# A change to a kernel

A Trainium2 kernel in raw Bass. Each change is traced through the code before it is run; then its result is given, and at the end why.

## The inputs

From the reference program:

~~~python
kernel_name = 'mk_adaln_attn_ffn_d1_seqx_r8_3f3c92'
~~~

The reference program's inputs, by name, type and shape:

~~~text
x: float32 [8, 128, 512]
itok_B_3_7: int32 [8]
itok_B_0_2: int32 [8]
L0_cond_weight: float32 [8, 512, 512]
L0_attn_Wq: float32 [512, 512]
L0_attn_Wk: float32 [512, 128]
L0_attn_Wv: float32 [512, 128]
L0_attn_Wo: float32 [512, 512]
L0_attn_cos: float32 [512, 16]
L0_attn_sin: float32 [512, 16]
L0_cond2_W: float32 [512, 512]
L0_cond2_lora_A: float32 [5, 512, 32]
L0_cond2_lora_B_w: float32 [512, 32]
L0_ffn_W_base: float32 [512, 512]
L0_ffn_b_base: float32 [512]
L0_ffn_W_router: float32 [8, 512]
L0_ffn_A: float32 [8, 16, 512]
L0_ffn_B: float32 [8, 512, 16]
~~~

## The kernel

This version passes the check below. Parts that the changes do not touch are left out, as marked.

~~~python
from contextlib import ExitStack
import concourse.bass as bass
from concourse import mybir
ALU = mybir.AluOpType
ACT = mybir.ActivationFunctionType
AX_X = mybir.AxisListType.X
AX_XY = mybir.AxisListType.XY
F32 = mybir.dt.float32
F32R = mybir.dt.float32r
U32 = mybir.dt.uint32
I32 = mybir.dt.int32
BF16 = mybir.dt.bfloat16
P = 128
MASKED = -3.0e38
def build_program(nc, x, x_t, cond_ids, lora_ids, cond_w_t, w_q, w_kv, w_o, cos, sin, w2, lora_a, lora_b,
                  base_t, base_bias, router_t, experts_a_t, experts_b, out):
    BATCH, T, D = x.shape
    assert T == P
    KT = D // P
    HD = cos.shape[1]
    KV = w_kv.shape[1] // 2
    GROUPS = KV // HD
    PER = D // KV
    HEADS = GROUPS * PER
    PAIRS = GROUPS // 2
    TILE = 2 * HD
    assert KV == P and TILE == 32 and PAIRS == 4 and PER == 4
    EXPERTS = router_t.shape[1]
    RANK = experts_a_t.shape[1] // EXPERTS
    LR = lora_a.shape[2]
    GATES = EXPERTS + EXPERTS * RANK
    NCOND, NLORA = cond_w_t.shape[0], lora_a.shape[0]
    QK = D + KV
    QKV = D + 2 * KV
    FFN = GATES + D
    HALF = FFN // 2
    LEFT = D - HALF
    SCORE_SCALE = float(HD) ** -0.5
    LORA_SCALE = 16 / 32
    MOE_SCALE = 32 / 16
    with ExitStack() as ctx:
        def sb(name, shape, dt=F32):
            return ctx.enter_context(nc.sbuf_tensor(name, shape, dt))
        def sem(name):
            return ctx.enter_context(nc.semaphore(name))
        assert P // LR == 4
        LOW_X, LOW_B, LOW_A = 1, 2, 3
        class Pair:
            def __init__(self, hi, lo):
                self.hi, self.lo = hi, lo
        def pair(name, shape):
            return Pair(sb(name + "_hi", shape, F32R), sb(name + "_lo", shape, F32R))
        bank = [ctx.enter_context(nc.psum_tensor(f"bank{i}", [P, 512], F32)) for i in range(8)]
        s_ps = bank[0:4]
        c_ps, d_ps, x_ps, y_ps = bank[4:8]
        SIDE = slice(D - P, D)
# ... lines 57 to 65 left out
        def part(at, size):
            return shared[:, at:at + KT * size].rearrange("p (k n) -> p k n", k=KT)
# ... lines 68 to 172 left out
        low_done, low_hi, low_lo = sem("low_done"), sem("low_hi"), sem("low_lo")
        gates_done, gating, top_exped, x_base_added, hidden_ready = (
            sem("gates_done"), sem("gating"), sem("top_exped"), sem("x_base_added"), sem("hidden_ready"))
        ht_done, ht_hi, ht_lo, ffn_done, out_ready = (sem("ht_done"), sem("ht_hi"), sem("ht_lo"), sem("ffn_done"),
                                                      sem("out_ready"))
        FUSED = 2 * (KT + 1)
# ... lines 179 to 181 left out
        max_ps = lambda t: d_ps if t == LAST else c_ps
        left_ps = lambda r: s_ps[2] if r == LAST else c_ps
        base_ps = lambda r: s_ps[0] if r == LAST else c_ps
        right_ps = lambda r: s_ps[3] if r == LAST else x_ps
        fused_cols = (slice(0, HALF), slice(HALF, FFN))
        fused_ps = lambda n: (c_ps if n % 2 and n < 8 else x_ps)[:, 0:HALF]
# ... lines 188 to 190 left out
        LAST = BATCH - 1
        ROUNDS = range(1, LAST - 1)
# ... lines 193 to 209 left out
            def load_batch(b):
                n = sp.value_load(ids[0:1, b + BATCH:b + BATCH + 1], min_val=0, max_val=NLORA - 1)
                if b > 0:
                    sp.wait_ge(a_lo, b)
                sp.dma_start(a_raw[:, :, :], lora_a[bass.ds(n, 1), :, :].rearrange("a (k p) r -> p (a k) r", p=P)
                             ).then_inc(a_in, 16)
                if b > 0:
                    sp.wait_ge(x1_ready, b)
                sp.dma_start(x_nat[:, :], x[b:b + 1, :, :].rearrange("a s d -> s (a d)")).then_inc(x_in, 16)
            def store(q):
                sp.wait_ge(out_ready, q + 1)
                sp.dma_start(out[q:q + 1, :, :].rearrange("a s d -> s (a d)"), out_sb[:, :]).then_inc(out_free, 16)
# ... lines 222 to 246 left out
            def later_weights():
                sp.dma_start(bias_row[:, :], base_bias.partition_broadcast(P)).then_inc(bias_in, 16)
                sp.dma_start(stage_c[:, :], experts_b).then_inc(b_in, 16)
                sp.wait_ge(w2_lo, KT)
                sp.dma_start(stage_b[:, :].rearrange("p (k n) -> p k n", k=KT),
                             w_o.rearrange("(k p) n -> p k n", p=P)).then_inc(o_in, 16)
# ... lines 253 to 299 left out
            def split_xt(g):
                pool.wait_ge(xt_hi, g + 1)
                pool.tensor_tensor(xt.lo[:, :, :], xt_raw[:, :, :], f32(xt.hi[:, :, :]), ALU.subtract
                                   ).then_inc(xt_lo, 1)
            def split_condition(g, k):
                pool.wait_ge(cond_hi, KT * g + k + 1)
                pool.tensor_tensor(cond_w.lo[:, k, :], cond_raw[:, k, :], f32(cond_w.hi[:, k, :]), ALU.subtract
                                   ).then_inc(cond_lo, 1)
            def split_output():
                for k in range(KT):
                    pool.wait_ge(o_hi, k + 1)
                    pool.tensor_tensor(o_w.lo[:, k, :], stage_b[:, k * D:(k + 1) * D], f32(o_w.hi[:, k, :]),
                                       ALU.subtract).then_inc(o_lo, 1)
            def split_experts():
                pool.wait_ge(b_hi, 1)
                pool.tensor_tensor(moe_b.lo, stage_c[:, :], f32(moe_b.hi), ALU.subtract).then_inc(b_lo, 1)
            def split_a(b):
                pool.wait_ge(a_hi, b + 1)
                pool.tensor_tensor(lora_aws(b)[:, :, LOW_A, :], a_raw[:, :, :], f32(lora_aws(b)[:, :, 0, :]), ALU.subtract
                                   ).then_inc(a_lo, 1)
            def add_rotated(f, multiplied, at, w):
                pool.wait_ge(multiplied, f + 1)
                pool.tensor_tensor(qk[:, at:at + w], rope_a[:, at:at + w], rope_b[:, at:at + w], ALU.add
                                   ).then_inc(qk_ready, 1)
            def add_bias(r):
                if r == 0:
                    pool.wait_ge(bias_in, 16)
                pool.wait_ge(x1_ready, r + 1)
                if 0 < r < LAST:
                    pool.wait_ge(out_ready, r)
                pool.tensor_tensor(x1_biases(r), x1[:, :], bias_row[:, :], ALU.add).then_inc(x1b_ready, 1)
# ... lines 331 to 369 left out
        def _(act):
            def copy(out, in_, scale=1.0):
                return nc.scalar.activation(out, in_, ACT.Copy, scale=scale)
            def split_xt(g):
                act.wait_ge(xt_in, 16 * (g + 1))
                copy(flat(xt.hi), flat(xt_raw)).then_inc(xt_hi, 1)
            def split_condition(g, ks):
                for k in ks:
                    if g == 0:
                        act.wait_ge(cond_first_in[k], 16)
                    else:
                        act.wait_ge(cond_in, 16 * g)
                    copy(cond_w.hi[:, k, :], cond_raw[:, k, :]).then_inc(cond_hi, 1)
            def split_qkv(k):
                act.wait_ge(qkv_in[k], 32)
                copy(qkv_w.hi[:, k, :], stage_a[:, k * QKV:(k + 1) * QKV]).then_inc(qkv_hi, 1)
            def split_rank():
                act.wait_ge(lb_in, 16)
                copy(lora_bw.hi[:, :, :, :], four_times(lora_b_raw)).then_inc(lb_hi, 1)
            def split_second(k):
                act.wait_ge(w2_in[k], 16)
                copy(w2_w.hi[:, k, :], stage_b[:, k * D:(k + 1) * D]).then_inc(w2_hi, 1)
            def split_ffn(k):
                act.wait_ge(ffn_in, 32)
                act.wait_ge(base_in[k], 16)
                copy(ffn_w.hi[:, k, :], stage_d[:, k * FFN:(k + 1) * FFN]).then_inc(ffn_hi, 1)
            def split_fused(n):
                act.wait_ge(fused, n + 1)
                to = lora_g[:, fused_cols[n % 2]] if n < 2 else fused_w.hi[:, n // 2 - 1, fused_cols[n % 2]]
                copy(to, fused_ps(n)).then_inc(fused_hi, 1)
            def split_output():
                act.wait_ge(o_in, 16)
                act.wait_ge(fused, FUSED)
                for k in range(KT):
                    copy(o_w.hi[:, k, :], stage_b[:, k * D:(k + 1) * D]).then_inc(o_hi, 1)
                act.wait_ge(b_in, 16)
                copy(moe_b.hi, stage_c[:, :]).then_inc(b_hi, 1)
            def split_a(b):
                act.wait_ge(a_in, 16 * (b + 1))
                copy(lora_aws(b)[:, :, 0:LOW_A, :], a_raw[:, :, :].unsqueeze(2).broadcast_to([P, KT, LOW_A, LR])
                     ).then_inc(a_hi, 1)
            def exp_top(q):
                act.wait_ge(gating, 6 * q + 4)
                nc.scalar.activation(top_exp[:, :], top_less[:, :], ACT.Exp).then_inc(top_exped, 1)
            def copy_c(f):
                act.wait_ge(c_done, f + 1)
                copy(turn[:, :], y_ps[:, :]).then_inc(c_copied, 1)
            def split_hidden(q):
                act.wait_ge(ht_done, q + 1)
                copy(hidden_t.hi, hidden_ps(q)[:, SIDE]).then_inc(ht_hi, 1)
            def split_c(f):
                act.wait_ge(ct_done, f + 1)
                copy(flat(c_t.hi), y_ps[:, :]).then_inc(ct_hi, 1)
            def spread_maxima(t):
                if t > 0:
                    act.wait_ge(scored_t, 8 * t)
                act.wait_ge(max_t, t + 1)
                for p in range(PER):
                    last = copy(max_rows[:, p, :], max_ps(t)[:, SIDE], own_p[:, p:p + 1])
                last.then_inc(max_spread, 1)
            def split_context(r):
                act.wait_ge(ctx_normed, r + 1)
                copy(flat(ctx_t.hi), ctx_n[:, :]).then_inc(ctx_hi, 1)
            def copy_v(f):
                act.wait_ge(kv_done, f + 1)
                if f == 0:
                    act.wait_ge(zeroed, 9)
                v = d_ps[:, KV:2 * KV].rearrange("s (j e d) -> s j e d", e=2, d=HD)
                for e in range(2):
                    copy(v_ones[f % 2][e][:, :, 0, :], v[:, :, e, :]).then_inc(v_ready, 1)
            def split_qk(f):
                act.wait_ge(qkt_done, f + 1)
                if f == 0:
                    act.wait_ge(owns_made, 3)
                for e in range(2):
                    copy(k_pad[f % 2].hi[:, e, :], d_ps[:, SIDE], own_e[:, e:e + 1]).then_inc(k_hi, 1)
                copy(flat(q_t[f % 2].hi), y_ps[:, :], SCORE_SCALE).then_inc(q_hi, 1)
            def exp_scores(t, e):
                if t == 0:
                    act.wait_ge((qkv_lo, ffn_lo)[e], KT)
                if t > 0:
                    act.wait_ge(ctx_done, 2 * t - 1 + e)
                for j in range(PAIRS):
                    act.wait_ge(scored_t, 8 * t + PAIRS * e + j + 1)
                    nc.scalar.activation(probs_t[e][j], s_ps[j][:, :], ACT.Exp).then_inc(exped, 1)
            def split_x1(r):
                act.wait_ge(x1t_done, r + 1)
                copy(flat(x1_ts(r).hi), attn_ps(r)[:, :]).then_inc(x1t_hi, 1)
            def split_low(r):
                act.wait_ge(low_done, r + 1)
                copy(low_ts(r), d_ps[:, 0:P], LORA_SCALE).then_inc(low_hi, 1)
            split_rank()
            split_xt(0)
            for k in range(KT):
                split_ffn(k)
            split_condition(0, range(KT))
            split_fused(0)
            split_second(0)
            split_second(1)
            copy_c(0)
            split_second(2)
            split_second(3)
            split_fused(1)
            split_c(0)
            split_qkv(0)
            split_qkv(1)
            split_fused(2)
            split_qkv(2)
            split_fused(3)
            split_qkv(3)
            split_fused(4)
            split_condition(1, range(2))
            copy_v(0)
            split_condition(1, range(2, KT))
            split_fused(5)
            split_xt(1)
            split_fused(6)
            split_qk(0)
            split_fused(7)
            copy_c(1)
            split_c(1)
            split_condition(2, range(KT))
            split_xt(2)
            copy_v(1)
            spread_maxima(0)
            exp_scores(0, 0)
            split_qk(1)
            split_fused(8)
            exp_scores(0, 1)
            split_fused(9)
            split_a(0)
            split_output()
            for t in ROUNDS:
                f, r, q, g = t + 1, t - 1, t - 2, t + 2
                prep = batch(f) and batch(g)
                if batch(q):
                    exp_top(q)
                if batch(f):
                    copy_c(f)
                if batch(q):
                    split_hidden(q)
                if batch(f):
                    split_c(f)
                if prep:
                    split_condition(g, range(KT))
                    split_xt(g)
                if batch(f):
                    copy_v(f)
                if batch(t):
                    spread_maxima(t)
                if batch(r):
                    split_context(r)
                if batch(t):
                    exp_scores(t, 0)
                if batch(f):
                    split_qk(f)
                if batch(r):
                    split_x1(r)
                if batch(t):
                    exp_scores(t, 1)
                if batch(r):
                    split_low(r)
                if batch(t):
                    split_a(t)
            b, c, d = LAST - 2, LAST - 1, LAST
            exp_top(b - 1)
            copy_c(d)
            split_hidden(b - 1)
            split_c(d)
            copy_v(d)
            spread_maxima(c)
            split_context(b)
            exp_scores(c, 0)
            split_qk(d)
            split_x1(b)
            exp_scores(c, 1)
            split_low(b)
            split_a(c)
            exp_top(b)
            spread_maxima(d)
            exp_scores(d, 0)
            split_context(c)
            exp_scores(d, 1)
            split_hidden(b)
            split_a(d)
            split_x1(c)
            split_context(d)
            split_low(c)
            split_x1(d)
            split_low(d)
            exp_top(c)
            split_hidden(c)
            exp_top(d)
            split_hidden(d)
        @block.vector
        def _(dve):
            def low_of(lo, value, hi):
                return nc.vector.tensor_tensor(lo, value, f32(hi), ALU.subtract)
            def owns():
                dve.wait_ge(tables_made, 1)
                nc.vector.tensor_reduce(own_e[:, :], ident[:, :].rearrange("r (j e d) -> r e j d", e=2, d=HD), AX_XY,
                                        ALU.add).then_inc(owns_made, 1)
                nc.vector.tensor_reduce(own_p[:, :], ident[:, :].rearrange("r (a p e) -> r p a e", p=PER, e=2), AX_XY,
                                        ALU.add).then_inc(owns_made, 1)
                nc.vector.tensor_reduce(own_max[:, :],
                                        ident[:, :].rearrange("r (j i e) -> r e j i", i=TILE // 2, e=2)
                                        [:, :, :, 0:2 * PER], AX_XY, ALU.add).then_inc(owns_made, 1)
                dve.wait_ge(owns_made, 3)
                for e in range(2):
                    nc.vector.tensor_copy(pick_max[e][:, :], own_max[:, e:e + 1].broadcast_to([P, P])
                                          ).then_inc(owns_made, 1)
                dve.wait_ge(tables_made, 2 + PAIRS)
                nc.vector.tensor_copy(ident_b[:, :], ident[:, :]).then_inc(owns_made, 1)
                nc.vector.tensor_copy(later_b[:, :, :], later[:, :, :]).then_inc(owns_made, 1)
            def split_condition(k):
                dve.wait_ge(cond_hi, k + 1)
                low_of(cond_w.lo[:, k, :], cond_raw[:, k, :], cond_w.hi[:, k, :]).then_inc(cond_lo_first, 1)
            def split_qkv(k):
                dve.wait_ge(qkv_hi, k + 1)
                low_of(qkv_w.lo[:, k, :], stage_a[:, k * QKV:(k + 1) * QKV], qkv_w.hi[:, k, :]).then_inc(qkv_lo, 1)
            def sign_sin():
                dve.wait_ge(tables_in, 32)
                nc.vector.tensor_scalar(rope_sin[:, 0:HD // 2], rope_sin[:, 0:HD // 2], -1.0, None, ALU.mult
                                        ).then_inc(sin_signed, 1)
            def split_rank():
                dve.wait_ge(lb_hi, 1)
                low_of(lora_bw.lo[:, :, :, :], four_times(lora_b_raw), lora_bw.hi[:, :, :, :]).then_inc(lb_lo, 1)
            def split_second(k):
                dve.wait_ge(w2_hi, k + 1)
                low_of(w2_w.lo[:, k, :], stage_b[:, k * D:(k + 1) * D], w2_w.hi[:, k, :]).then_inc(w2_lo, 1)
            def split_ffn(k):
                dve.wait_ge(ffn_hi, k + 1)
                low_of(ffn_w.lo[:, k, :], stage_d[:, k * FFN:(k + 1) * FFN], ffn_w.hi[:, k, :]).then_inc(ffn_lo, 1)
            def split_fused(n):
                dve.wait_ge(fused_hi, n + 1)
                cols = fused_cols[n % 2]
                if n < 2:
                    rows = slice(LOW_B * LR, (LOW_B + 1) * LR)
                    low_of(lora_g[rows, cols], fused_ps(n)[rows, :], lora_g[rows, cols]).then_inc(fused_lo, 1)
                else:
                    low_of(fused_w.lo[:, n // 2 - 1, cols], fused_ps(n), fused_w.hi[:, n // 2 - 1, cols]
                           ).then_inc(fused_lo, 1)
            def maxima(t, p):
                dve.wait_ge(scored, PER * t + (2 if p < 2 else PER))
                if t > 0 or p > 1:
                    dve.wait_ge(maxed, HEADS * t + 2 * PAIRS * (p - 1))
                nc.vector.memset(waited[0:1, p:p + 1], 0.0)
                for j in range(PAIRS):
                    for e in range(2):
                        at = (p % 2) * 2 * P + e * P
                        nc.vector.tensor_tensor_reduce(thrown[:, p % 2, j, e, :], s_ps[j][:, at:at + P], causal[:, :], -1.0,
                                                       -MASKED, ALU.add, ALU.min,
                                                       neg_max[:, j, 2 * p + e:2 * p + e + 1]).then_inc(maxed, 1)
            def split_maxima(t):
                if t > 0:
                    dve.wait_ge(max_t, t)
                dve.wait_ge(maxed, HEADS * (t + 1))
                nc.vector.tensor_copy(max_cols[:, :, 0, :].bitcast(F32R), neg_max[:, :, :]).then_inc(max_split, 1)
                dve.wait_ge(max_split, 2 * t + 1)
                nc.vector.tensor_tensor(max_cols[:, :, 1, :], neg_max[:, :, :], max_cols[:, :, 0, :], ALU.subtract
                                        ).then_inc(max_split, 1)
            def turn_context(r, e):
                dve.wait_ge(ctx_done, 2 * r + e + 1)
                if r > 0:
                    dve.wait_ge(ctx_scaled, 2 * r - 1 + e)
                nc.vector.transpose(turned[e][:, :, :, :].rearrange("q b s d -> q (b s d)"), ctx_ps(r, e)[:, :]
                                    ).then_inc(ctx_turned, 1)
            def scale_context(r, e):
                dve.wait_ge(ctx_turned, 2 * r + e + 1)
                nc.vector.reciprocal(inv_sum[:, e, :], turned[e][:, :, 1, 0]).then_inc(inverted, 1)
                dve.wait_ge(inverted, 2 * r + e + 1)
                if r > 0:
                    dve.wait_ge(ctx_normed, r)
                nc.vector.tensor_tensor(scaled[:, :, e, :], turned[e][:, :, 0, :],
                                        inv_sum[:, e, :].unsqueeze(2).broadcast_to([P, D // TILE, HD]), ALU.mult
                                        ).then_inc(ctx_scaled, 1)
            def turn_back(r):
                dve.wait_ge(ctx_scaled, 2 * (r + 1))
                if r > 0:
                    dve.wait_ge(ctx_lo, r)
                nc.vector.transpose(ctx_n[:, :], scaled[:, :, :, :].rearrange("q b e d -> q (b e d)")
                                    ).then_inc(ctx_normed, 1)
            def split_context(r):
                dve.wait_ge(ctx_hi, r + 1)
                low_of(flat(ctx_t.lo), ctx_n[:, :], flat(ctx_t.hi)).then_inc(ctx_lo, 1)
            def split_c(f):
                dve.wait_ge(ct_hi, f + 1)
                low_of(flat(c_t.lo), y_ps[:, :], flat(c_t.hi)).then_inc(ct_lo, 1)
            def rotate(f, src, at, n):
                half = HD // 2
                head = lambda tile, at: tile[:, at:at + n * HD].rearrange("s (h d) -> s h d", d=HD)
                tab = lambda tile, lo, w: tile[:, lo:lo + w].unsqueeze(1).broadcast_to([P, n, w])
                nc.vector.tensor_tensor(head(rope_a, at), head(src, 0), tab(rope_cos, 0, HD), ALU.mult)
                for to, frm in ((0, half), (half, 0)):
                    last = nc.vector.tensor_tensor(head(rope_b, at)[:, :, to:to + half],
                                                   head(src, 0)[:, :, frm:frm + half],
                                                   tab(rope_sin, to, half), ALU.mult)
                return last
            def rotate_q(f):
                dve.wait_ge(q_done, f + 1)
                if f == 0:
                    dve.wait_ge(sin_signed, 1)
                else:
                    dve.wait_ge(qkt_done, f)
                rotate(f, y_ps, 0, D // HD).then_inc(rope_q, 1)
            def rotate_k(f):
                dve.wait_ge(v_ready, 2 * (f + 1))
                if f == 0:
                    dve.wait_ge(sin_signed, 1)
                else:
                    dve.wait_ge(qkt_done, f)
                rotate(f, d_ps, D, GROUPS).then_inc(rope_k, 1)
            def split_k(f):
                dve.wait_ge(k_hi, 2 * (f + 1))
                for e in range(2):
                    nc.vector.scalar_tensor_tensor(k_pad[f % 2].lo[:, e, :], d_ps[:, SIDE], own_e[:, e:e + 1],
                                                   f32(k_pad[f % 2].hi[:, e, :]), ALU.mult, ALU.subtract
                                                   ).then_inc(k_lo, 1)
            def split_q(f):
                dve.wait_ge(q_hi, f + 1)
                nc.vector.scalar_tensor_tensor(flat(q_t[f % 2].lo), y_ps[:, :], SCORE_SCALE,
                                               f32(flat(q_t[f % 2].hi)), ALU.mult, ALU.subtract).then_inc(q_lo, 1)
            def add_x(r):
                dve.wait_ge(attn_done, r + 1)
                dve.wait_ge(x_in, 16 * (r + 1))
                if r > 0:
                    dve.wait_ge(x1b_ready, r)
                nc.vector.tensor_tensor(x1[:, :], attn_ps(r)[:, :], x_nat[:, :], ALU.add).then_inc(x1_ready, 1)
            def split_x1(r):
                dve.wait_ge(x1t_hi, r + 1)
                low_of(flat(x1_ts(r).lo), attn_ps(r)[:, :], flat(x1_ts(r).hi)).then_inc(x1t_lo, 1)
            def split_low(r):
                dve.wait_ge(low_hi, r + 1)
                rows = slice(LOW_X * LR, (LOW_X + 1) * LR)
                nc.vector.scalar_tensor_tensor(low_ts(r)[rows, :], d_ps[rows, 0:P], LORA_SCALE, f32(low_ts(r)[rows, :]),
                                               ALU.mult, ALU.subtract).then_inc(low_lo, 1)
            def choose_experts(q):
                n = 6 * q
                dve.wait_ge(gates_done, q + 1)
                nc.vector.tensor_copy(gates[:, :], left_ps(q)[:, 0:GATES]).then_inc(gating, 1)
                dve.wait_ge(gating, n + 1)
                nc.vector.tensor_reduce(neg_top[:, :], gates[:, 0:EXPERTS], AX_X, ALU.max, negate=True
                                        ).then_inc(gating, 1)
                nc.vector.max(top[:, :], gates[:, 0:EXPERTS]).then_inc(gating, 1)
                dve.wait_ge(gating, n + 3)
                nc.vector.tensor_scalar(top_less[:, :], top[:, 0:2], neg_top[:, 0:1], None, ALU.add
                                        ).then_inc(gating, 1)
                nc.vector.max_index(top_at[:, :], top[:, :], gates[:, 0:EXPERTS]).then_inc(gating, 1)
                dve.wait_ge(gating, n + 5)
                nc.vector.tensor_copy(top_no[:, :], top_at[:, 0:2]).then_inc(gating, 1)
            def add_x_base(q):
                dve.wait_ge(x1b_ready, q + 1)
                nc.vector.tensor_tensor(x1_bias[:, 0:LEFT], base_ps(q)[:, GATES:HALF], x1_bias[:, 0:LEFT], ALU.add
                                        ).then_inc(x_base_added, 1)
            def gate_hidden(q):
                n = 6 * q
                dve.wait_ge(top_exped, q + 1)
                nc.vector.tensor_reduce(top_sum[:, :], top_exp[:, :], AX_X, ALU.add).then_inc(hidden_ready, 1)
                dve.wait_ge(hidden_ready, n + 1)
                nc.vector.reciprocal(top_inv[:, :], top_sum[:, :]).then_inc(hidden_ready, 1)
                dve.wait_ge(hidden_ready, n + 2)
                nc.vector.tensor_scalar(top_w[:, :], top_exp[:, :], top_inv[:, 0:1], MOE_SCALE, ALU.mult, ALU.mult
                                        ).then_inc(hidden_ready, 1)
                dve.wait_ge(hidden_ready, n + 3)
                dve.wait_ge(gating, n + 6)
                for i in range(2):
                    last = nc.vector.tensor_scalar(pick[:, i, :], expert_no[:, :], top_no[:, i:i + 1],
                                                   top_w[:, i:i + 1], ALU.is_equal, ALU.mult)
                last.then_inc(hidden_ready, 1)
                dve.wait_ge(hidden_ready, n + 4)
                nc.vector.tensor_tensor(gate[:, :], pick[:, 0, :], pick[:, 1, :], ALU.add).then_inc(hidden_ready, 1)
                dve.wait_ge(hidden_ready, n + 5)
                nc.vector.tensor_tensor(hidden[:, :].rearrange("s (e n) -> s e n", n=RANK),
                                        gates[:, EXPERTS:GATES].rearrange("s (e n) -> s e n", n=RANK),
                                        gate[:, :].unsqueeze(2).broadcast_to([P, EXPERTS, RANK]), ALU.mult
                                        ).then_inc(hidden_ready, 1)
            def split_hidden(q):
                dve.wait_ge(ht_hi, q + 1)
                low_of(hidden_t.lo, hidden_ps(q)[:, SIDE], hidden_t.hi).then_inc(ht_lo, 1)
            def add_out(q):
                dve.wait_ge(ffn_done, q + 1)
                dve.wait_ge(x_base_added, q + 1)
                dve.wait_ge(out_free, 16 * (q + 1))
                nc.vector.tensor_tensor(out_sb[:, LEFT:], right_ps(q)[:, 0:HALF], x1_bias[:, LEFT:], ALU.add)
                nc.vector.tensor_tensor(out_sb[:, 0:LEFT], right_ps(q)[:, HALF:D], x1_bias[:, 0:LEFT], ALU.add
                                        ).then_inc(out_ready, 1)
            def add_last():
                dve.wait_ge(x1b_ready, BATCH)
                dve.wait_ge(ffn_done, BATCH)
                nc.vector.tensor_tensor(out_last[:, LEFT:], right_ps(LAST)[:, 0:HALF], x1_bias_last[:, LEFT:], ALU.add
                                        ).then_inc(out_ready, 1)
                dve.wait_ge(ffn_done, BATCH + 1)
                nc.vector.tensor_tensor(out_last[:, 0:LEFT], base_ps(LAST)[:, GATES:HALF], x1_bias_last[:, 0:LEFT], ALU.add
                                        ).then_inc(out_ready, 1)
            owns()
            split_rank()
            for k in range(KT):
                split_ffn(k)
            for k in range(KT):
                split_condition(k)
            split_fused(0)
            for k in range(KT):
                split_second(k)
            split_fused(1)
            split_c(0)
            split_qkv(0)
            split_qkv(1)
            split_fused(2)
            split_qkv(2)
            split_fused(3)
            split_qkv(3)
            sign_sin()
            split_fused(4)
            rotate_k(0)
            rotate_q(0)
            split_fused(5)
            split_fused(6)
            split_k(0)
            split_q(0)
            split_fused(7)
            dve.wait_ge(tables_made, 2)
            maxima(0, 0)
            maxima(0, 1)
            split_c(1)
            maxima(0, 2)
            maxima(0, 3)
            split_maxima(0)
            rotate_k(1)
            rotate_q(1)
            split_k(1)
            split_q(1)
            split_fused(8)
            split_fused(9)
            for t in ROUNDS:
                f, r, q = t + 1, t - 1, t - 2
                if batch(q):
                    choose_experts(q)
                    add_x_base(q)
                if batch(t):
                    maxima(t, 0)
                if batch(q):
                    gate_hidden(q)
                if batch(t):
                    maxima(t, 1)
                if batch(q):
                    split_hidden(q)
                if batch(r):
                    turn_context(r, 0)
                if batch(f):
                    split_c(f)
                if batch(r):
                    scale_context(r, 0)
                if batch(t):
                    maxima(t, 2)
                if batch(r):
                    turn_context(r, 1)
                if batch(t):
                    maxima(t, 3)
                if batch(t):
                    split_maxima(t)
                if batch(r):
                    scale_context(r, 1)
                    turn_back(r)
                if batch(q):
                    add_out(q)
                if batch(f):
                    rotate_k(f)
                    rotate_q(f)
                if batch(r):
                    split_context(r)
                if batch(r):
                    add_x(r)
                if batch(f):
                    split_k(f)
                if batch(r):
                    split_x1(r)
                if batch(f):
                    split_q(f)
                if batch(r):
                    split_low(r)
            b, c, d = LAST - 2, LAST - 1, LAST
            choose_experts(b - 1)
            add_x_base(b - 1)
            maxima(c, 0)
            gate_hidden(b - 1)
            maxima(c, 1)
            turn_context(b, 0)
            split_hidden(b - 1)
            split_c(d)
            scale_context(b, 0)
            maxima(c, 2)
            turn_context(b, 1)
            maxima(c, 3)
            split_maxima(c)
            scale_context(b, 1)
            turn_back(b)
            add_out(b - 1)
            rotate_k(d)
            rotate_q(d)
            split_context(b)
            add_x(b)
            split_k(d)
            split_x1(b)
            split_q(d)
            split_low(b)
            maxima(d, 0)
            maxima(d, 1)
            choose_experts(b)
            add_x_base(b)
            maxima(d, 2)
            maxima(d, 3)
            split_maxima(d)
            turn_context(c, 0)
            scale_context(c, 0)
            turn_context(c, 1)
            scale_context(c, 1)
            turn_back(c)
            split_context(c)
            gate_hidden(b)
            turn_context(d, 0)
            scale_context(d, 0)
            add_x(c)
            split_hidden(b)
            turn_context(d, 1)
            scale_context(d, 1)
            turn_back(d)
            split_x1(c)
            split_context(d)
            add_out(b)
            add_x(d)
            split_low(c)
            split_x1(d)
            choose_experts(c)
            add_x_base(c)
            split_low(d)
            gate_hidden(c)
            split_hidden(c)
            choose_experts(d)
            gate_hidden(d)
            split_hidden(d)
            add_out(c)
            add_last()
        @block.tensor
        def _(pe):
            def with_high(out, lhs, rhs, cols, landed=None):
                for k in range(KT):
                    if landed is not None:
                        pe.wait_ge(landed, k + 1)
                    nc.tensor.matmul(out, lhs.hi[:, k, :], rhs.hi[:, k, cols], start=(k == 0), stop=False)
                    nc.tensor.matmul(out, lhs.hi[:, k, :], rhs.lo[:, k, cols], start=False, stop=False)
            def with_low(out, lhs, rhs, cols, last=True):
                for k in range(KT):
                    mm = nc.tensor.matmul(out, lhs.lo[:, k, :], rhs.hi[:, k, cols], start=False,
                                          stop=(last and k == KT - 1))
                return mm
            def transposes(out, tile):
                for k in range(KT):
                    mm = nc.tensor.transpose(out[:, k * P:(k + 1) * P], tile[:, k * P:(k + 1) * P], ident[:, :])
                return mm
            passes = lambda a, b: ((a.hi, b.hi), (a.hi, b.lo), (a.lo, b.hi))
            def score(t, p):
                if p == 0:
                    pe.wait_ge(k_lo, 2 * (t + 1))
                    pe.wait_ge(q_lo, t + 1)
                    if t > 0:
                        pe.wait_ge(exped, 8 * t)
                elif p == 2:
                    pe.wait_ge(maxed, HEADS * t + HEADS // 2)
                at = (p % 2) * 2 * P
                for n, (query, key) in enumerate(passes(q_t[t % 2], k_pad[t % 2])):
                    for j in range(PAIRS):
                        mm = nc.tensor.matmul(s_ps[j][:, at:at + 2 * P], query[tile_rows(j), p, :],
                                              key[tile_rows(j), :, :], start=(n == 0), stop=(n == 2))
                mm.then_inc(scored, 1)
            def transpose_maxima(t):
                pe.wait_ge(max_split, 2 * (t + 1))
                if t == 0:
                    pe.wait_ge(fused_lo, 8)
                if 0 < t < LAST:
                    pe.wait_ge(ctx_turned, 2 * t - 1)
                nc.tensor.transpose(max_ps(t)[:, SIDE], max_cols[:, :, :, :].rearrange("t j i h -> t (j i h)"), ident[:, :]
                                    ).then_inc(max_t, 1)
            def score_t(t, e):
                if e == 0:
                    pe.wait_ge(maxed, HEADS * (t + 1))
                    if t == 0:
                        pe.wait_ge(owns_made, 7)
                for j in range(PAIRS):
                    if e == 1:
                        pe.wait_ge(exped, 8 * t + j + 1)
                    for b in range(PAIRS):
                        nc.tensor.matmul(s_ps[j][tile_rows(b), :], ident_b[tile_rows(j), tile_rows(j)],
                                         later_b[tile_rows(j), b, :].unsqueeze(1).broadcast_to([TILE, PER, P]),
                                         start=True, stop=False)
                for key, query in passes(k_pad[t % 2], q_t[t % 2]):
                    for j in range(PAIRS):
                        nc.tensor.matmul(s_ps[j][:, :], key[tile_rows(j), e, :], query[tile_rows(j), :, :],
                                         start=False, stop=False)
                if e == 0:
                    pe.wait_ge(max_spread, t + 1)
                for j in range(PAIRS):
                    nc.tensor.matmul(s_ps[j][:, :], pick_max[e][tile_rows(j), :], max_rows[tile_rows(j), :, :],
                                     start=False, stop=True).then_inc(scored_t, 1)
            def context(r, e):
                if e == 0:
                    pe.wait_ge(v_ready, 2 * (r + 1))
                    if r == LAST:
                        pe.wait_ge(ctx_turned, 2 * r)
                    elif r == LAST - 1:
                        pe.wait_ge(q_lo, BATCH)
                    elif r > 0:
                        pe.wait_ge(x_base_added, r)
                elif r == LAST - 1:
                    pe.wait_ge(x_base_added, r)
                elif 0 < r < LAST:
                    pe.wait_ge(ht_lo, r)
                    pe.wait_ge(low_lo, r)
                for j in range(PAIRS):
                    pe.wait_ge(exped, 8 * r + PAIRS * e + j + 1)
                    mm = nc.tensor.matmul(ctx_ps(r, e)[tile_rows(j), :], v_ones[r % 2][e][:, j, :, :], probs_t[e][j],
                                          start=True, stop=True)
                mm.then_inc(ctx_done, 1)
            def condition(f):
                pe.wait_ge(xt_hi, f + 1)
                pe.wait_ge(xt_lo, f + 1)
                if f > 0:
                    pe.wait_ge(q_lo, f)
                for k in range(KT):
                    if f == 0:
                        pe.wait_ge(cond_lo_first, k + 1)
                    else:
                        pe.wait_ge(cond_lo, KT * (f - 1) + k + 1)
                    nc.tensor.matmul(y_ps[:, :], xt.hi[:, k, :], cond_w.hi[:, k, :], start=(k == 0), stop=False)
                    nc.tensor.matmul(y_ps[:, :], xt.hi[:, k, :], cond_w.lo[:, k, :], start=False, stop=False)
                    mm = nc.tensor.matmul(y_ps[:, :], xt.lo[:, k, :], cond_w.hi[:, k, :], start=False,
                                          stop=(k == KT - 1))
                mm.then_inc(c_done, 1)
            def transpose_c(f):
                pe.wait_ge(c_copied, f + 1)
                if f == 0:
                    pe.wait_ge(tables_made, 1)
                transposes(y_ps, turn).then_inc(ct_done, 1)
            def project_q(f):
                pe.wait_ge(ct_lo, f + 1)
                with_high(y_ps[:, :], c_t, qkv_w, slice(0, D), qkv_lo if f == 0 else None)
                with_low(y_ps[:, :], c_t, qkv_w, slice(0, D)).then_inc(q_done, 1)
            def project_kv(f):
                if f > 1:
                    pe.wait_ge(ctx_turned, 2 * (f - 1))
                with_high(d_ps[:, 0:2 * KV], c_t, qkv_w, slice(D, QKV))
                with_low(d_ps[:, 0:2 * KV], c_t, qkv_w, slice(D, QKV)).then_inc(kv_done, 1)
            def transpose_qk(f):
                pe.wait_ge(qk_ready, 2 * (f + 1))
                nc.tensor.transpose(d_ps[:, SIDE], qk[:, D:QK], ident[:, :])
                transposes(y_ps, qk).then_inc(qkt_done, 1)
            def project_out(r):
                pe.wait_ge(o_lo, KT)
                pe.wait_ge(ctx_hi, r + 1)
                if r == LAST:
                    pe.wait_ge(exped, 8 * BATCH)
                elif r == LAST - 1:
                    pe.wait_ge(ctx_turned, 2 * r + 1)
                elif r > 0:
                    pe.wait_ge(out_ready, r)
                with_high(attn_ps(r)[:, :], ctx_t, o_w, slice(0, D))
                pe.wait_ge(ctx_lo, r + 1)
                with_low(attn_ps(r)[:, :], ctx_t, o_w, slice(0, D)).then_inc(attn_done, 1)
            def transpose_x1(r):
                pe.wait_ge(x1_ready, r + 1)
                transposes(attn_ps(r), x1).then_inc(x1t_done, 1)
            def project_low(r):
                f = r + 2
                if batch(f):
                    pe.wait_ge(k_lo, 2 * (f + 1))
                if r == LAST - 1:
                    pe.wait_ge(ht_lo, r)
                if r == LAST:
                    pe.wait_ge(low_lo, r)
                pe.wait_ge(x1t_hi, r + 1)
                pe.wait_ge(x1t_lo, r + 1)
                pe.wait_ge(a_lo, r + 1)
                for k in range(KT):
                    for rows in (x1_ts(r).hi, x1_ts(r).lo):
                        mm = nc.tensor.matmul(d_ps[:, 0:P], lora_aws(r)[:, k, :, :].rearrange("p a r -> p (a r)"),
                                              rows[:, k, :], start=(k == 0 and rows is x1_ts(r).hi),
                                              stop=(k == KT - 1 and rows is x1_ts(r).lo))
                mm.then_inc(low_done, 1)
# ... lines 1057 to 1065 left out
            def ffn_low(r, n, to, part=slice(0, HALF)):
                cols = slice(n * HALF + part.start, n * HALF + part.stop)
                with_low(to[:, part], x1_ts(r), fused_w, cols, last=False)
                pe.wait_ge(low_lo, r + 1)
                return nc.tensor.matmul(to[:, part], low_ts(r), lora_g[:, cols], start=False, stop=(n == 0 and part.start == 0))
            def project_ffn(r, n, to, part=slice(0, HALF)):
                ffn_high(r, n, to, part)
                return ffn_low(r, n, to, part)
            def transpose_hidden(q):
                pe.wait_ge(hidden_ready, 6 * (q + 1))
                if q == LAST - 2:
                    pe.wait_ge(max_spread, BATCH)
                nc.tensor.transpose(hidden_ps(q)[:, SIDE], hidden[:, :], ident[:, :]).then_inc(ht_done, 1)
            def finish_ffn(q):
                pe.wait_ge(b_lo, 1)
                pe.wait_ge(ht_hi, q + 1)
                left = (right_ps(q)[:, HALF:D], slice(0, LEFT), True)
                if q == LAST:
                    left = (base_ps(q)[:, GATES:HALF], slice(0, LEFT), False)
                for to, cols, first in ((right_ps(q)[:, 0:HALF], slice(LEFT, D), False), left):
                    nc.tensor.matmul(to, hidden_t.hi, moe_b.hi[:, cols], start=first, stop=False)
                    nc.tensor.matmul(to, hidden_t.hi, moe_b.lo[:, cols], start=False, stop=False)
                    if cols.start > 0:
                        pe.wait_ge(ht_lo, q + 1)
                    mm = nc.tensor.matmul(to, hidden_t.lo, moe_b.hi[:, cols], start=False, stop=True)
                    if q == LAST:
                        mm.then_inc(ffn_done, 1)
                if q < LAST:
                    mm.then_inc(ffn_done, 1)
# ... lines 1095 to 1102 left out
                        pe.wait_ge(ffn_lo, k + 1)
                    if n == 2:
                        pe.wait_ge(w2_lo, k + 1)
                    if n < 2:
                        hi, lo = (w[:, k, :, :].rearrange("p a r -> p (a r)") for w in (lora_bw.hi, lora_bw.lo))
                    else:
                        rows = slice((n // 2 - 1) * P, n // 2 * P)
                        hi, lo = w2_w.hi[:, k, rows], w2_w.lo[:, k, rows]
                    nc.tensor.matmul(fused_ps(n), hi, ffn_w.hi[:, k, cols], start=(k == 0), stop=False)
                    nc.tensor.matmul(fused_ps(n), hi, ffn_w.lo[:, k, cols], start=False, stop=False)
                    mm = nc.tensor.matmul(fused_ps(n), lo, ffn_w.hi[:, k, cols], start=False, stop=(k == KT - 1))
                mm.then_inc(fused, 1)
            def warm_up(n):
                pe.wait_ge(tables_made, 1)
                for _ in range(n):
                    nc.tensor.matmul(d_ps[:, 0:P], ident[:, :], ident[:, :], start=True, stop=True)
            def keep_busy(n):
                for _ in range(n):
                    nc.tensor.matmul(d_ps[:, 0:D - P], ident_b[:, :], later_b[:, 0:PAIRS - 1, :], start=True, stop=True)
            warm_up(16)
            fuse(0)
            condition(0)
            fuse(1)
            transpose_c(0)
            fuse(2)
            fuse(3)
            fuse(4)
            project_q(0)
            project_kv(0)
            fuse(5)
            fuse(6)
            transpose_qk(0)
            fuse(7)
            score(0, 0)
            score(0, 1)
            condition(1)
            transpose_c(1)
            score(0, 2)
            score(0, 3)
            project_q(1)
            project_kv(1)
            transpose_maxima(0)
            score_t(0, 0)
            fuse(8)
            transpose_qk(1)
            score_t(0, 1)
            fuse(9)
            score(1, 0)
            score(1, 1)
            for t in ROUNDS:
                f, r, q = t + 1, t - 1, t - 2
                if batch(f):
                    condition(f)
                if batch(r):
                    if t == 1:
                        pe.wait_ge(fused_lo, FUSED)
                    context(r, 0)
                if batch(q):
                    transpose_hidden(q)
                if batch(f):
                    transpose_c(f)
                if batch(t):
                    score(t, 2)
                    score(t, 3)
                if batch(q):
                    finish_ffn(q)
                if batch(r):
                    context(r, 1)
                if batch(f):
                    project_q(f)
                if batch(f):
                    project_kv(f)
                if batch(t):
                    transpose_maxima(t)
                    score_t(t, 0)
                if batch(r):
                    project_out(r)
                if batch(f):
                    transpose_qk(f)
                if batch(r):
                    transpose_x1(r)
                if batch(t):
                    score_t(t, 1)
                if batch(r):
                    project_low(r)
                    project_ffn(r, 0, left_ps(r)).then_inc(gates_done, 1)
                if batch(f):
                    score(f, 0)
                    score(f, 1)
                if batch(r):
                    project_ffn(r, 1, right_ps(r))
            b, c, d = LAST - 2, LAST - 1, LAST
            condition(d)
            context(b, 0)
            transpose_hidden(b - 1)
            transpose_c(d)
            score(c, 2)
            score(c, 3)
            finish_ffn(b - 1)
            context(b, 1)
            project_q(d)
            project_kv(d)
            transpose_maxima(c)
            score_t(c, 0)
            project_out(b)
            transpose_qk(d)
            transpose_x1(b)
            score_t(c, 1)
            project_low(b)
            ffn_high(b, 0, left_ps(b))
            score(d, 0)
            score(d, 1)
            ffn_low(b, 0, left_ps(b)).then_inc(gates_done, 1)
            context(c, 0)
            keep_busy(6)
            score(d, 2)
            score(d, 3)
            context(c, 1)
            keep_busy(14)
            transpose_maxima(d)
            score_t(d, 0)
            project_ffn(b, 1, right_ps(b))
            context(d, 0)
            score_t(d, 1)
            project_out(c)
            transpose_hidden(b)
            context(d, 1)
            transpose_x1(c)
            finish_ffn(b)
            keep_busy(6)
            project_out(d)
            project_low(c)
            transpose_x1(d)
            project_ffn(c, 0, left_ps(c)).then_inc(gates_done, 1)
            project_low(d)
            project_ffn(c, 1, right_ps(c))
            project_ffn(d, 0, left_ps(d), slice(0, GATES)).then_inc(gates_done, 1)
            transpose_hidden(c)
            project_ffn(d, 0, base_ps(d), slice(GATES, HALF))
            finish_ffn(c)
            project_ffn(d, 1, right_ps(d))
            transpose_hidden(d)
            finish_ffn(d)
def kernel(x, itok_B_3_7, itok_B_0_2, L0_cond_weight, L0_attn_Wq, L0_attn_Wk, L0_attn_Wv, L0_attn_Wo, L0_attn_cos,
           L0_attn_sin, L0_cond2_W, L0_cond2_lora_A, L0_cond2_lora_B_w, L0_ffn_W_base, L0_ffn_b_base,
           L0_ffn_W_router, L0_ffn_A, L0_ffn_B):
    import numpy as np
    import concourse.bacc as bacc
    from concourse.bass_utils import run_bass_kernel_spmd
    lay = np.ascontiguousarray
    a = {k: np.asarray(v) for k, v in locals().items() if k[0] in "xiL"}
    D = a["x"].shape[2]
    HD = a["L0_attn_cos"].shape[1]
    KV = a["L0_attn_Wk"].shape[1]
    GROUPS, PER = KV // HD, D // KV
    experts, _, rank = a["L0_ffn_B"].shape
    arrays = {
        "x": lay(a["x"]),
        "x_t": lay(a["x"].transpose(0, 2, 1)),
        "cond_ids": lay(a["itok_B_3_7"]),
        "lora_ids": lay(a["itok_B_0_2"]),
        "cond_w_t": lay(a["L0_cond_weight"].transpose(0, 2, 1)),
        "w_q": lay(a["L0_attn_Wq"].reshape(D, GROUPS, PER, HD).transpose(0, 2, 1, 3).reshape(D, D)),
        "w_kv": lay(np.concatenate([a["L0_attn_Wk"], a["L0_attn_Wv"]], axis=1)),
        "w_o": lay(a["L0_attn_Wo"].reshape(GROUPS, PER, HD, D).transpose(1, 0, 2, 3).reshape(D, D)),
        "cos": lay(a["L0_attn_cos"]),
        "sin": lay(a["L0_attn_sin"]),
        "w2": lay(a["L0_cond2_W"]),
        "lora_a": lay(a["L0_cond2_lora_A"]),
        "lora_b": lay(a["L0_cond2_lora_B_w"]),
        "base_t": lay(a["L0_ffn_W_base"].T),
        "base_bias": lay(a["L0_ffn_b_base"]),
        "router_t": lay(a["L0_ffn_W_router"].T),
        "experts_a_t": lay(a["L0_ffn_A"].reshape(experts * rank, D).T),
        "experts_b": lay(a["L0_ffn_B"].transpose(0, 2, 1).reshape(experts * rank, D)),
    }
    nc = bacc.Bacc("TRN2", target_bir_lowering=False, num_devices=1)
    aps = {n: nc.dram_tensor(n, v.shape, mybir.dt.from_np(v.dtype), kind="ExternalInput").ap()
           for n, v in arrays.items()}
    out = nc.dram_tensor("out", a["x"].shape, F32, kind="ExternalOutput").ap()
    build_program(nc, **aps, out=out)
    r = run_bass_kernel_spmd(nc, [arrays], core_ids=[0])
    return r.results[0]["out"]
~~~

## The check

Each version is built for the chip and then run in the instruction-level simulator with its race detector on. The run must end, and the outputs must be finite and agree with the reference within bounds. A version can fail by a data race, a semaphore race, a deadlock, NaN or inf, wrong values, a read of memory that it has not written, or a refusal by the build. The simulator fills memory that was never written with NaN and refuses most reads of bytes that still belong to an earlier tile.

## Change 1, to the kernel above

~~~diff
--- before.py
+++ after.py
@@ -546,18 +546,18 @@
             split_low(b)
             split_a(c)
             exp_top(b)
+            split_context(c)
             spread_maxima(d)
             exp_scores(d, 0)
-            split_context(c)
+            split_x1(c)
             exp_scores(d, 1)
+            split_low(c)
             split_hidden(b)
             split_a(d)
-            split_x1(c)
+            exp_top(c)
             split_context(d)
-            split_low(c)
             split_x1(d)
             split_low(d)
-            exp_top(c)
             split_hidden(c)
             exp_top(d)
             split_hidden(d)
@@ -873,36 +873,36 @@
             split_q(d)
             split_low(b)
             maxima(d, 0)
-            maxima(d, 1)
             choose_experts(b)
             add_x_base(b)
-            maxima(d, 2)
-            maxima(d, 3)
-            split_maxima(d)
+            maxima(d, 1)
             turn_context(c, 0)
             scale_context(c, 0)
             turn_context(c, 1)
             scale_context(c, 1)
             turn_back(c)
+            maxima(d, 2)
             split_context(c)
+            maxima(d, 3)
+            split_maxima(d)
+            add_x(c)
             gate_hidden(b)
+            split_x1(c)
             turn_context(d, 0)
             scale_context(d, 0)
-            add_x(c)
+            split_low(c)
             split_hidden(b)
             turn_context(d, 1)
             scale_context(d, 1)
             turn_back(d)
-            split_x1(c)
+            choose_experts(c)
+            add_x_base(c)
             split_context(d)
             add_out(b)
+            gate_hidden(c)
             add_x(d)
-            split_low(c)
             split_x1(d)
-            choose_experts(c)
-            add_x_base(c)
             split_low(d)
-            gate_hidden(c)
             split_hidden(c)
             choose_experts(d)
             gate_hidden(d)
@@ -1215,25 +1215,23 @@
             ffn_low(b, 0, left_ps(b)).then_inc(gates_done, 1)
             context(c, 0)
             keep_busy(6)
+            context(c, 1)
             score(d, 2)
             score(d, 3)
-            context(c, 1)
-            keep_busy(14)
+            project_ffn(b, 1, right_ps(b))
+            project_out(c)
             transpose_maxima(d)
             score_t(d, 0)
-            project_ffn(b, 1, right_ps(b))
+            transpose_x1(c)
             context(d, 0)
             score_t(d, 1)
-            project_out(c)
+            project_low(c)
             transpose_hidden(b)
             context(d, 1)
-            transpose_x1(c)
+            project_ffn(c, 0, left_ps(c)).then_inc(gates_done, 1)
             finish_ffn(b)
-            keep_busy(6)
             project_out(d)
-            project_low(c)
             transpose_x1(d)
-            project_ffn(c, 0, left_ps(c)).then_inc(gates_done, 1)
             project_low(d)
             project_ffn(c, 1, right_ps(c))
             project_ffn(d, 0, left_ps(d), slice(0, GATES)).then_inc(gates_done, 1)
~~~

### Trace

1. Hunks in order.
- ACT tail: `split_context(c)` moves ahead of `spread_maxima(d)`. `split_x1(c)` and `split_low(c)` move around `exp_scores(d, 1)`, ahead of `split_hidden(b)`. `exp_top(c)` moves up. Touched: ctx_hi, x1t_hi, low_hi, ht_hi, top_exped.
- DVE tail: the c-context block moves between `maxima(d, 1)` and `maxima(d, 2)`. `add_x(c)`, `split_x1(c)`, `split_low(c)`, `choose_experts(c)`, `add_x_base(c)` and `gate_hidden(c)` move up. Touched: ctx_turned, x1_ready, x1t_lo, low_lo, gating, x_base_added.
- PE tail: `context(c, 1)` goes before `score(d, 2)`. `project_ffn(b, 1)`, `project_out(c)`, `transpose_x1(c)`, `project_low(c)` and `project_ffn(c, 0)` move up. `keep_busy(14)` and the second `keep_busy(6)` go. Banks: c_ps, d_ps, x_ps, s_ps and those behind ctx_ps, attn_ps and hidden_ps, whose definitions are left out.

2. Numbers. HEADS = 8·4 = 32, and each `maxima` adds 8 to maxed. For illustration BATCH = 8 is taken, so LAST = 7, b = 5, c = 6, d = 7. The counts below hold for any BATCH, since b = LAST-2 and c = LAST-1.

3. Can `context(c, 1)` start so early? It waits `pe.wait_ge(x_base_added, r)`, that is 6, met by `add_x_base(5)`. On DVE that follows `maxima(d, 0)` and `choose_experts(b)`. Those need scored 4·7+2, from `score(d, 0)` and `score(d, 1)`, and gates_done 6, from `ffn_low(b, 0, ...)`. All of these are earlier on PE. The wait is met.

4. Does DVE then meet PE at `score(d, 2)`? That waits `pe.wait_ge(maxed, HEADS * t + HEADS // 2)` = 224+16, reached after `maxima(d, 1)`, which is ahead of the c-context block. In that block `turn_context(c, 1)` needs ctx_done 14, from `context(c, 1)`, earlier on PE. Then `maxima(d, 2)` needs scored 32, which `score(d, 3)` supplies. There is no cycle here.

5. `project_out(c)` waits ctx_hi 7 and ctx_lo 7. ACT's `split_context(c)` needs only ctx_normed 7, from `turn_back(c)`, and DVE's `split_context(c)` follows `maxima(d, 2)`. Its wait `ctx_turned, 2 * r + 1` = 13 is met in the same block. This also proceeds. `project_ffn(b, 1, ...)` before it goes through `ffn_high`, which is left out; its waits are not guessed at.

6. `transpose_maxima(d)` needs max_split 16, from `split_maxima(d)`, which follows `maxima(d, 3)`. `score_t(d, 0)` needs maxed 256 and max_spread 8; ACT runs `spread_maxima(d)` after `split_context(c)`. `transpose_x1(c)` needs x1_ready 7, from `add_x(c)`, which follows attn_done 7. `context(d, 0)` needs ctx_turned 14 and exped 57 to 60. `score_t(d, 1)` needs exped 57 to 60 too. PE therefore reaches the moved `project_low(c)`, subject to the hidden waits.

7. What must hold at `project_low(c)`? Here r = 6 = LAST-1, so `if r == LAST - 1:` gives `pe.wait_ge(ht_lo, r)`, that is ht_lo >= 6. The increments come one per `split_hidden(q)` on DVE. The ROUNDS loop, t = 1..5, covers q = 0..3, and `split_hidden(b - 1)` covers q = 4, for a total of 5. The sixth is `split_hidden(b)`.

8. Can the sixth arrive? DVE's `split_hidden(b)` waits `ht_hi, q + 1` = 6. ACT's `split_hidden(b)` waits `act.wait_ge(ht_done, q + 1)` = 6. ht_done is incremented only in `transpose_hidden`, on PE. Before the change `transpose_hidden(b)` preceded `project_low(c)`. Now the PE list reads `score_t(d, 1)`, `project_low(c)`, `transpose_hidden(b)`. The wait stands ahead of the very instruction that begins its own chain on the same in-order stream. The semaphore stays at 5.

9. Does any other queue break this? ACT has `split_low(c)` ahead of `split_hidden(b)`, needing low_done 7 from the blocked `project_low(c)`. DVE likewise has `split_low(c)` ahead of `split_hidden(b)`. Both would block there too, so two further edges close on the same point. The unseen Pool lines cannot supply ht_done in place of the PE transpose without preempting its data.

10. Remaining place: `project_ffn(c, 0, left_ps(c))` now writes c_ps before `project_out(d)`, whose ctx_hi wait followed both turns of d. Whether c_ps still holds `ctx_ps(d, 0)` then depends on left-out lines. It also lies behind the blocked `project_low(c)`, so it is never reached.

11. Weighing: the c_ps overlap is only possible, and unreachable. The ht_lo wait is certain on every schedule, since it depends on PE program order alone. The forecast is that PE stops at `project_low(c)` with ht_lo one short, ACT and DVE stop at `split_low(c)`, and the run ends as a deadlock.

Verdict before the run: it deadlocks (chance of passing: 3 in 100).

### Result

The version deadlocked.

~~~text
DeadlockException: Deadlock detected!
simulate(): machine quiescent with 20 timeline(s) still parked — deadlock:
  core 0 I-1069: parked on SemWait { wait: SyncWait { sync_type: semaphore, id: 190, ant_name: Some("low_done"), wait_mode: sem_ge_imm, wait_value: Some(7), wait_reg: None }, receive_overhead_ns: 8 }
  core 0 I-2077: parked on SemWait { wait: SyncWait { sync_type: semaphore, id: 191, ant_name: Some("low_hi"), wait_mode: sem_ge_imm, wait_value: Some(7), wait_reg: None }, receive_overhead_ns: 7 }
[cut]
~~~

## Trying a fix

Trace steps 7-9 found this: low_done 7 parks ACT's split_low(c), low_hi 7 parks DVE's. All three queues need split_hidden(b)'s chain first. Separately, add_x_base(c) needs x1b_ready 7, whose add_bias(c) needs out_ready 6 from the later add_out(b).

~~~diff
--- before.py
+++ after.py
@@ -552,6 +552,6 @@
             split_x1(c)
             exp_scores(d, 1)
+            split_hidden(b)
             split_low(c)
-            split_hidden(b)
             split_a(d)
             exp_top(c)
@@ -891,13 +891,13 @@
             turn_context(d, 0)
             scale_context(d, 0)
+            split_hidden(b)
             split_low(c)
-            split_hidden(b)
             turn_context(d, 1)
             scale_context(d, 1)
             turn_back(d)
             choose_experts(c)
-            add_x_base(c)
             split_context(d)
             add_out(b)
+            add_x_base(c)
             gate_hidden(c)
             add_x(d)
@@ -1226,6 +1226,6 @@
             context(d, 0)
             score_t(d, 1)
+            transpose_hidden(b)
             project_low(c)
-            transpose_hidden(b)
             context(d, 1)
             project_ffn(c, 0, left_ps(c)).then_inc(gates_done, 1)
~~~

ht_lo can now reach 6 before project_low(c), and out_ready 6 precedes the wait for x1b_ready 7. The restored ht_lo wait also follows turn_context(d, 0) on DVE, so it likely protects c_ps before project_ffn(c, 0). Left-out waits in ffn_high, the Pool order and buffer overlaps remain the main risk; the printed queues show no further cycle. Chance of passing: 82 in 100.

The patched version passed the check.

The pass confirms that the three hunks together end the run with correct values; the version was not run on a chip. It cures the printed wait and gives up `project_low(c)` ahead of `transpose_hidden(b)`, and `add_x_base(c)` ahead of `add_out(b)`. No hunk was tested alone, so the run does not prove the `add_x_base(c)` fault; that rests on the printed waits. The `ht_lo` wait was not "restored": change 1 never removed it, and the patch only makes it reachable.

## Why change 1 failed

The deciding rule comes from the code: each engine issues its stream in order, so an engine parked on a wait cannot issue the later instruction that must satisfy it. Before the change, `transpose_hidden(b)` preceded `project_low(c)` on PE, and `split_hidden(b)` preceded `split_low(c)` on ACT and DVE. Each of these three orders closes a cycle when reversed.

The second fault is read from the code and was not shown by a run. `x1_bias` holds batch b's values until `add_out(b)` has read them, so `add_bias(c)` waits for that call, and DVE cannot wait for `add_bias(c)` in front of it. Before the change `add_out(b)` stood first.

A chip would hang too: the Trainium skill's TensorE page lets only LDWEIGHTS be pulled ahead, and matmuls stay in program order.

The trace in hindsight. The forecast of a deadlock was right, and steps 7 to 9 decided it.

Step 1 lists `add_x_base(c)` among the moved calls, but no later step follows its wait on x1b_ready. That wait would have blocked DVE once the first cycle was gone.

Step 10 is false in "depends on left-out lines". DVE runs `turn_context(d, 0)`, and waits for it in `scale_context(d, 0)` (ctx_turned 15), before `split_hidden(b)`. The ht_lo 6 wait gates `project_low(c)`, ahead of `project_ffn(c, 0, ...)`. Printed lines thus close that overlap, and the patched version keeps them. Step 11's "only possible" falls with it. Step 2 says too much in "The counts below hold for any BATCH": numbers such as 224 and 6 are for BATCH = 8, and only the relations between them hold for other sizes.

Step 5 left `ffn_high` open. ACT reaches its park only after `exp_scores(d, 1)`, which needs `score_t(d, 1)`, so PE did get past `project_ffn(b, 1, ...)`.

To carry over. When blocks are reordered across several engine streams, check for every wait in a moved block or passed by one, conditional ones included, that no instruction in the chain producing the awaited count stands behind that wait, either on the same stream or, through a further wait, on another stream. Here that meant counting `ht_lo` for r == LAST - 1, comparing the order of `split_low` and `split_hidden` on every engine, and following `x1b_ready` through Pool back to `add_out(b)`.
